# Two Fourier layers with normalisation and channel mixing over image batches

A Trainium2 kernel in raw Bass, and a series of changes to it. Each change is traced through the code, then its result is given.

`pass_1` takes each image to its low Fourier modes, `norm_0` and `mix_project` scale and mix the modes and write the planes `planes_0` and `planes_1`, and `pass_2` turns the planes back into pixels. In `pass_2` the planes are loaded into `D` and relaid into `by_channel`; the tensor engine multiplies them by `waves_w`, and the scalar and vector engines store the products as fp16 parts in `high_tile` and `low_tile`, two tiles of 16 units each. For each tile `fill_tiles` issues seven copies from the GpSimd queue that rearrange partitions into `low_tile` and the zeroed `tile_0`. The tensor engine then runs 64 steps per image, 32 per tile, reading one unit of the tiles at each step. Semaphore counts alone tie the engines together: `tiles_cleared` for the memsets, `col_taken` for the columns, and `tiles_filled`, 112 per call, for the copies.

## The inputs

The reference program's inputs, by name, type and shape:

~~~text
x: float32 [8, 256, 256, 64]
L0_conv_conv: float32 [2, 16, 16, 64, 64]
L0_conv_skip_kernel: float32 [64, 64]
L0_conv_skip_bias: float32 [64]
L1_conv_fw1: float32 [64, 64, 32, 32, 2]
L1_conv_fw2: float32 [64, 64, 32, 32, 2]
L1_conv_W: float32 [64, 64]
L1_conv_b: float32 [64]
~~~

## The kernel

This version passes the check below. Parts that the changes do not touch are left out, as marked.

~~~python
from contextlib import ExitStack
import numpy as np
import concourse.bass as bass
from concourse import mybir
F32 = mybir.dt.float32
F16 = mybir.dt.float16
ALU = mybir.AluOpType
ACT = mybir.ActivationFunctionType
AX = mybir.AxisListType
N = 256
C = 64
P = 128
HALVES = N // P
K0 = 16
K1 = 32
EPS = 1e-5
CW = 16
QUADS = 4
ROW_W = 8
TURN_C = 4
COLUMN_K = 8
KC = 4
OH = C // 2
class Memory:
    def __init__(self, nc):
        self.nc, self.stack = nc, ExitStack()
    def sb(self, name, shape, dt=F32):
        return self.stack.enter_context(self.nc.sbuf_tensor(name, shape, dt))
    def ps(self, name, shape, dt=F32):
        return self.stack.enter_context(self.nc.psum_tensor(name, shape, dt))
    def sem(self, name):
        return self.stack.enter_context(self.nc.semaphore(name))
    def __enter__(self):
        return self
    def __exit__(self, *e):
        return self.stack.__exit__(*e)
def pass_1(nc, B, x, modes, lent, gram, constants, rows_dft, cols_dft, eye):
    with Memory(nc) as m:
# ... lines 39 to 63 left out
        STEPS = P // CW
        HALF_STEPS = 2 * STEPS
        TURN_STEPS = C // (2 * TURN_C)
        def modes_of(b, i, last):
            image = modes[:, b:b + 1] if last else modes[:, bass.ds(b, 1), :, :, :]
            return image.rearrange("p o (j i a) r y -> p i a (o j) (r y)", i=2, a=COLUMN_K // 2)[:, i]
        def turn_bank(b, s, i):
            if b is LAST and s % 2:
                return row_ps[i][:, :, :].rearrange("p w c -> p (w c)").rearrange("p (c n) -> p c n", n=P)
            return turn_ps[i][:, :, :]
        LAST = B - 1
        def images(eng, image):
            image(0, 0, False, False)
            with eng.Fori(0, (B - 2) // 2) as n:
                image(2 * n + 1, 1, True, False)
                image(2 * n + 2, 0, True, False)
            image(B - 1, 1, True, True)
        @block.sync
        def _(sp):
            with sp.Fori(0, B) as b:
                for t in range(STEPS):
                    for i in range(QUADS):
                        hh, blk = divmod(i, 2)
                        sp.wait_ge(low, (b * STEPS + t) * QUADS + i + 1)
                        sp.dma_start(
                            stage[t % 2][i][:, :, :],
                            x[bass.ds(b, 1), hh * P:(hh + 1) * P, blk * P + t * CW:blk * P + (t + 1) * CW, :]
                            .rearrange("o h w c -> h (o w) c")).then_inc(landed[t % 2][i], 16)
        def next_step(b, t):
            return (b, t + 1) if t + 1 < STEPS else (b + 1, 0)
        @block.scalar
        def _(act):
            def split(b, t, i):
                act.wait_ge(landed[t % 2][i], 16 * (b * (STEPS // 2) + t // 2 + 1))
                if i == 0:
                    act.wait_ge(parts_used, b * STEPS + t + 1)
                nc.scalar.activation(parts[t % 2][:, i, :, 0:C], stage[t % 2][i][:, :, :], ACT.Copy).then_inc(high, 1)
            def take_rows(b, parity, t, lag):
                act.wait_ge(rows_ready, 2 * (b * STEPS + t) + 1)
                if t == 0 and lag:
                    act.wait_ge(turn_ready, b * 2 * TURN_STEPS)
                j = t * CW
                nc.scalar.activation(rows[parity][:, :, j:j + ROW_W], row_ps[0][:, :, :].rearrange("p w c -> p c w"),
                                     ACT.Copy).then_inc(rows_taken[0], 1)
            def take_turn(b, s):
                act.wait_ge(turn_ready, ((b + 1) * TURN_STEPS + s) * 2 + 1)
                if s == 0:
                    act.wait_ge(columns_ready, 2 * b + 1)
                c = s * 2 * TURN_C
                nc.scalar.activation(turned[:, :, c:c + TURN_C], turn_bank(b, s, 0).rearrange("p c n -> p n c"),
                                     ACT.Copy).then_inc(turn_taken[0], 1)
            def take_columns(b):
                act.wait_ge(columns_ready, 2 * b + 2)
                nc.scalar.activation(columns_out[0][:, :, :], column_ps[0][:, :, :], ACT.Copy,
                                     scale=1 / 256).then_inc(columns_taken[0], 1)
            def take_modes(b, last):
                act.wait_ge(modes_ready, 2 * b + 1)
                nc.scalar.activation(modes_of(b, 0, last), turn_ps[0][:, :, :].rearrange("p a (j y) -> p a j y", j=2),
                                     ACT.Copy).then_inc(modes_taken, 1)
# ... lines 123 to 150 left out
        def _(dve):
# ... lines 152 to 161 left out
            def split(b, t, i):
                dve.wait_ge(high, (b * STEPS + t) * QUADS + i + 1)
                v = parts[t % 2]
                nc.vector.tensor_tensor(v[:, i, :, C:2 * C], stage[t % 2][i][:, :, :], v[:, i, :, 0:C],
                                        ALU.subtract).then_inc(low, 1)
            def take_rows(b, parity, t, lag):
                dve.wait_ge(rows_ready, 2 * (b * STEPS + t) + 2)
# ... lines 169 to 180 left out
            def take_gram(b):
                dve.wait_ge(parts_used, (b + 1) * STEPS + 2)
                nc.vector.tensor_copy(gram[:, bass.ds(b, 1), :].rearrange("p o c -> p (o c)"),
                                      gram_ps[:, 0:2 * C]).then_inc(gram_taken, 1)
            def take_columns(b):
                dve.wait_ge(columns_ready, 2 * b + 3)
                nc.vector.tensor_scalar(columns_out[1][:, :, :], column_ps[1][:, :, :], 1 / 256, None,
                                        ALU.mult).then_inc(columns_taken[1], 1)
            def take_modes(b, last):
                dve.wait_ge(modes_ready, 2 * b + 2)
                nc.vector.tensor_copy(modes_of(b, 1, last), turn_ps[1][:, :, :].rearrange("p a (j y) -> p a j y", j=2)
                                      ).then_inc(modes_taken, 1)
# ... lines 193 to 221 left out
        @block.gpsimd
        def _(pool):
            for n, (dst, src) in enumerate(constants):
                pool.dma_start(dst, src).then_inc(constants_landed if n else rows_dft_landed, 16)
            pool.wait_ge(constants_landed, 16 * (len(constants) - 1))
        @block.tensor
        def _(pe):
            def row_products(b, t, half):
# ... lines 230 to 232 left out
                for hh in range(HALVES):
                    if half == 0:
                        pe.wait_ge(low, (b * STEPS + t) * QUADS + 2 * (hh + 1) + 2 * QUADS)
                    for p, q in ((0, 0), (0, 1), (1, 0)):
                        for blk in range(2):
# ... lines 238 to 256 left out
            def turn(b, parity, s):
                if s == 0:
                    for i in range(2):
                        pe.wait_ge(rows_taken[i], (b + 1) * STEPS + 1)
                    pe.wait_ge(modes_taken, 2 * b + 2)
                    pe.wait_ge(constants_landed, 16 * (len(constants) - 1))
                for i in range(2):
                    pe.wait_ge(turn_taken[i], b * TURN_STEPS + s + (0 if b is LAST and s >= 1 else 1))
                    for c in range(TURN_C):
                        last = nc.tensor.transpose(turn_bank(b, s, i)[:, c, :],
                                                   rows[parity][:, (2 * s + i) * TURN_C + c, :], eye[:, :])
                    last.then_inc(turn_ready, 1)
# ... lines 269 to 282 left out
            def turn_columns(b, i):
                pe.wait_ge(columns_taken[i], b + 2)
                for a in range(COLUMN_K // 2):
                    last = nc.tensor.transpose(turn_ps[i][:, a, :],
                                               columns_out[i][:, 2 * a:2 * a + 2, :].rearrange("p k c -> p (k c)"), eye[:, :])
                last.then_inc(modes_ready, 1)
# ... lines 289 to 310 left out
def fw_slot(weights, f):
    return weights[f * C:(f + 1) * C, :, :, :].rearrange("i o x y -> i o (x y)")
def fw_chunk(fw, at, part):
    return fw.rearrange("i o x y r -> i o (x y r)")[:, part * OH:(part + 1) * OH, at:at + KC * 2 * K1]
def norm_0(nc, B, gram, apply, planes_d, x1, fw, fw_first, fw_second, landed, w):
    MODES = K0 * K0
    MC = 64
    MB = 32
    XB = 8
    KH = K0 // 2
    with Memory(nc) as m:
# ... lines 322 to 330 left out
        A = m.sb("A", [P, B, C])
# ... lines 332 to 336 left out
        S = m.sb("S", [P, 2, KH, B, K0])
# ... lines 338 to 383 left out
        BANKS = MODES // MB
        PIECES = 2 * B
        def piece(t):
            b, q = divmod(t, 2)
            return x1[:, b, :, :, :].rearrange("p x r y -> p (x r y)")[:, q * 512:(q + 1) * 512]
        def pieces_of(bank):
            return range(bank * PIECES // BANKS, (bank + 1) * PIECES // BANKS)
        def plane_slots(t):
            plane, q = divmod(t, 2)
            return [plane_parts[:, plane, part, q::2, :] for part in range(2)]
        def input_modes(d, r, q):
            dst = mixed_in[d * C:(d + 1) * C, :, r, :].rearrange("p (k q y) b -> p q k y b", q=2, y=K0)[:, q]
            src = x1[q * C:(q + 1) * C, :, 0:KH, r if d == 0 else 1 - r, 0:K0].rearrange("p b k y -> p k y b")
            return dst, src, (minus_rstd if (d, r) == (1, 0) else rstd)[q * C:(q + 1) * C, :]
# ... lines 398 to 415 left out
        @block.gpsimd
        def _(pool):
            for d, other in ((0, 1), (1, 0)):
                nc.gpsimd.memset(both[d * C:(d + 1) * C, :, :, other, :], 0.0).then_inc(both_zeroed, 1)
            for d, other in ((slice(0, C), 1), (slice(C, P), 0)):
                nc.gpsimd.memset(apply[d, :, :, :, other], 0.0).then_inc(zeroed, 1)
            pool.wait_ge(rstd_ready, 1)
            for q in range(2):
                dst, src, scale = input_modes(1, 1, q)
                for k in range(KH):
                    nc.gpsimd.tensor_tensor(dst[:, k], src[:, k], scale.unsqueeze(1).to_broadcast([C, K0, B]),
                                            ALU.mult).then_inc(input_pool, 1)
            pool.wait_ge(zeroed, 2)
            pool.wait_ge(both_ready, 4)
            for d in range(2):
                half = slice(d * C, (d + 1) * C)
                for part in range(2):
                    nc.gpsimd.tensor_copy(apply[half, :, part, :, d], both[half, part, :, d, :]).then_inc(apply_ready, 1)
            pool.wait_ge(apply_ready, 4)
            for t in range(6):
                pool.wait_ge(plane_taken, 2 * (t + 1))
                high, low = plane_slots(t)
                nc.gpsimd.tensor_tensor(low, planes[t % 2][:, :, :], high, ALU.subtract).then_inc(plane_split, 1)
                plane = t // 2
                if t % 2 == 1:
                    pool.wait_ge(plane_split, t + 1)
                    for first, row, g in {0: ((0, 0, 0),), 1: ((1, K0, 0), (0, 0, 1)), 2: ((1, K0, 1),)}[plane]:
                        for part in range(2):
# ... lines 444 to 447 left out
        def _(act):
            for n in range(2):
                act.wait_ge(var_ready, n + 1)
                nc.scalar.activation(std[:, :], var[:, :], ACT.Sqrt).then_inc(std_ready, 1)
                if n == 1:
# ... lines 453 to 458 left out
                    break
                def high(t):
                    nc.scalar.activation(xm_parts[t % 2][:, 0, :], piece(t), ACT.Copy, scale=1 / 16).then_inc(xm_high, 1)
                high(0)
# ... lines 463 to 487 left out
        def _(dve):
            count = [0]
            def step(ins):
                count[0] += 1
                ins.then_inc(chain, 1)
                dve.wait_ge(chain, count[0])
# ... lines 494 to 572 left out
            def flat(t):
                return t[:, :, :, :, :].rearrange("p r x b y -> p (r x b y)")
# ... lines 575 to 595 left out
            for d in range(2):
                nc.vector.tensor_scalar(sums[d * C:(d + 1) * C, 0, :], x1[0:C, :, 0, 0, 0], 1 / N, None,
                                        ALU.mult).then_inc(sums_ready, 1)
            nc.vector.tensor_scalar(sums[:, 1, :], cross_sum[:, :], 2 / N / N, None, ALU.mult).then_inc(sums_ready, 1)
            norm(1)
            nc.vector.scalar_tensor_tensor(out=x1[0:C, :, 0, 0, 0], in0=means[0:C, 0, :], scalar=float(-N),
                                           in1=x1[0:C, :, 0, 0, 0], op0=ALU.mult, op1=ALU.add).then_inc(centered, 1)
            dve.wait_ge(centered, 1)
            for b in range(5):
                v = x1[:, b, :, :, :].rearrange("p x r y -> p (x r y)")
                nc.vector.tensor_scalar(v, v, rstd[:, b:b + 1], None, ALU.mult).then_inc(x1_ready[0], 1)
        @block.tensor
        def _(pe):
# ... lines 609 to 678 left out
ROWS = ROWS_1 + 2 * K0 - 1
# ... lines 680 to 684 left out
def spread(j, n):
    return slice(j, j + 8 * (n - 1) + 1, 8)
PARTS_IN = 8
def relay_part(copy, D, by_channel, n):
    part = slice(n * C // PARTS_IN, (n + 1) * C // PARTS_IN)
    v = by_channel[:, part, :]
    for dst, src in ((v[:, :, S1], D[:, SIN_1:ROWS_1, part]), (v[:, :, C1_AGAIN], D[:, COS_1 + 1:SIN_1, part]),
                     (v[:, :, C0], D[:, COS_0:SIN_0, part]), (v[:, :, S0], D[:, SIN_0:ROWS, part])):
        copy(dst, src.rearrange("p k c -> p c k"))
    copy(v[:, :, C1_FIRST], D[:, COS_1, part])
    return copy(v.rearrange("p c (a e) -> p c a e", e=8)[:, :, :, 4:6],
                D[:, COS_1 + 1:SIN_1, part].rearrange("p (a e) c -> p c a e", e=2))
PROJECT_SCALE = 1.0 / (N * float(np.sqrt(np.float32(N * (N // 2 + 1)))))
def mix_project(nc, B, x1, fw, weights, landed, planes_1, w):
    SL = 2
    MG = K1 // 4
    R = 2 * 2 * B
    PASSES = C // OH
    CHUNKS_1 = K1 // KC
    CHUNK_STEPS = PASSES * KC
    STEPS = CHUNKS_1 * CHUNK_STEPS
    LOADS = CHUNKS_1 * PASSES
    BANKS = 4
    FLUSH = 8
    HB = B // 2
    def x_of(f, slot):
        chunk, k = divmod(slot, KC)
        return slot if f == 0 else K1 - KC - chunk * KC + k
    def slot_of(f, k):
        if f == 0:
            return k
        chunk = (k - 1) // KC
        return chunk * KC + chunk * KC + KC - k
    def terms(k):
        return [f for f in range(2) if f == 0 and k < K1 or f == 1 and k > 0]
    def turn_at(step):
        chunk, s = divmod(step - KC - 1, CHUNK_STEPS)
        return chunk * KC + s if 0 <= chunk < CHUNKS_1 and s < KC else None
    def project_at(step):
        chunk, s = divmod(step - KC - 2, CHUNK_STEPS)
        if not 0 <= chunk < CHUNKS_1:
            return []
        return [k for k, at in ((chunk * KC, 0), (chunk * KC + 2, 2), (chunk * KC + 1, 3), (chunk * KC + 3, 4),
                                (K1 if chunk == CHUNKS_1 - 1 else None, 4)) if at == s and k is not None]
    order = [k for step in range(STEPS + 8) for k in project_at(step)]
    number = {k: n for n, k in enumerate(order)}
    def rows_of(blk):
        return range(blk * FLUSH, min((blk + 1) * FLUSH, K1 + 1))
    def flush_at(step):
        done = [number[k] + 1 for k in project_at(step)]
        return [blk for blk in range(K1 // FLUSH + 1) if rows_done(blk) in done]
    def rows_done(blk):
        return max(number[k] for k in rows_of(blk)) + 1
    with Memory(nc) as m:
        blocks = [m.sb(f"blocks{i}", [P, 2, 2, B, K1]) for i in range(KC)]
        mixed = [m.sb(f"mixed{i}", [P, MG, 2, C]) for i in range(KC)]
        T = [m.sb(f"mix_turned{i}", [P, 2, 2, B, K1]) for i in range(KC + 1)]
# ... lines 742 to 765 left out
        def turned(slot):
            chunk, k = divmod(slot, KC)
            return T[chunk % 2 if k == 0 else k + 1]
        def load(eng, f, n):
            chunk, part = divmod(n, PASSES)
            if n >= SL:
                eng.wait_ge(ready, (n - SL + 1) * KC)
            eng.dma_start(fw_slot(weights[n % SL], f), fw_chunk(fw[f], x_of(f, chunk * KC) * 2 * K1, part)
                          ).then_inc(landed[n % SL], 16)
        def row_pieces(blk, h):
            first, end = rows_of(blk)[0], rows_of(blk)[-1] + 1
            if h == 0:
                return slice(COS_1 + first, COS_1 + end), slice(0, end - first)
            skip = 1 if first == 0 else 0
            return slice(SIN_1 + first + skip - 1, SIN_1 + end - 1), slice(skip, end - first)
        def store(eng, blk, h, signal):
            eng.wait_ge(out_high, rows_done(blk))
            eng.wait_ge(out_low, rows_done(blk))
            rows, places = row_pieces(blk, h)
            for q in range(2):
                for bh in range(2):
                    eng.dma_start(planes_1[bh, :, q, :, rows, :].rearrange("p g k c -> p g (k c)"),
                                  out[blk % 2][:, q, bh, :, h, places, :].rearrange("p g k c -> p g (k c)")
                                  ).then_inc(signal[blk % 2], 16)
        def stores_of(i):
            return 64 * len([blk for blk in range(K1 // FLUSH + 1) if blk % 2 == i])
        @block.sync
        def _(sp):
# ... lines 794 to 798 left out
            for i in range(2):
                sp.wait_ge(stored[i], stores_of(i))
        @block.gpsimd
        def _(pool):
            def place(slot):
                f = slot % KC % 2
                half = slice(f * C, (f + 1) * C)
                if slot >= KC:
                    pool.wait_ge(ready, slot // KC * CHUNK_STEPS - KC + slot % KC + 1)
                nc.gpsimd.tensor_copy(blocks[slot % KC][half, f, :, :, :].rearrange("p r b y -> p b r y"),
                                      x1[half, :, x_of(f, slot) // 2, :, :]).then_inc(placed_pool, 1)
            for i in range(KC):
                place(i)
                nc.gpsimd.memset(blocks[i][0:C, 1, :, :, :], 0.0).then_inc(zeroed_pool, 1)
            for slot in range(KC, K1):
                place(slot)
        @block.scalar
        def _(act):
# ... lines 817 to 837 left out
            for step in range(STEPS + 8):
# ... lines 839 to 842 left out
                slot = turn_at(step)
                if slot is not None:
                    take_turn(slot)
                if step % KC == KC - 1 and step // KC + SL < LOADS:
# ... lines 847 to 850 left out
        def _(dve):
            def place(slot):
                f = 1 - slot % KC % 2
                src = slice((1 - f) * C, (2 - f) * C)
                nc.vector.tensor_copy(blocks[slot % KC][f * C:(f + 1) * C, f, :, :, :].rearrange("p r b y -> p b r y"),
                                      x1[src, :, x_of(f, slot) // 2, :, :]).then_inc(placed_dve, 1)
            def take_low(k):
                blk, at = divmod(k, FLUSH)
# ... lines 859 to 878 left out
            for d in range(2):
                half = slice(d * C, (d + 1) * C)
                nc.vector.tensor_tensor(W_eye[half, :], w["W"][half, :], w["eye"][half, half], ALU.add).then_inc(table_cleared, 1)
            nc.vector.memset(table[:, :, :, :, :, :], 0.0).then_inc(table_cleared, 1)
            nc.vector.memset(first_y[:, :], 0.0).then_inc(table_cleared, 1)
            dve.wait_ge(table_cleared, 4)
            for f in range(2):
                for r in range(2):
                    for part in range(2):
                        for h in range(2):
                            half, g = slice(part * C, (part + 1) * C), (r + part + h) % 2
                            minus = (r, part) == (1, 1) if h == 0 else ((r, part) == (0, 0)) != (f == 1)
                            nc.vector.tensor_scalar(table[half, f, r, g, h, :], W_eye[half, :], -1.0 if minus else 1.0, None,
                                                    ALU.mult).then_inc(table_ready, 1)
            nc.vector.memset(first_y[:, 0::K1], 1.0).then_inc(table_ready, 1)
            nc.vector.tensor_scalar(bias_n[:, :], w["bias"][:, :], N / PROJECT_SCALE, None, ALU.mult).then_inc(table_ready, 1)
            for step in range(STEPS + 8):
                for k in project_at(step):
# ... lines 897 to 900 left out
        def _(pe):
# ... lines 902 to 922 left out
            def turn(slot):
                chunk, k = divmod(slot, KC)
                pe.wait_ge(taken, chunk * CHUNK_STEPS + KC + k + 1 + BANKS)
                for i in range(2):
                    if slot >= 1:
                        pe.wait_ge(turn_taken, 2 * (slot - 1) + i + 1)
                    for g in range(MG // 2):
                        last = nc.tensor.transpose(ps_turn[i][:, g, :],
                                                   mixed[k][:, i * MG // 2 + g, :, :].rearrange("p w o -> p (w o)"), w["eye"][:, :])
                    last.then_inc(turn_ready, 1)
# ... lines 933 to 939 left out
                    pe.wait_ge(out_low, n - 1)
                for bh in range(2):
                    pairs = [(f, r) for f in terms(k) for r in range(2)]
                    for f, r in pairs:
                        last = nc.tensor.matmul(
                            ps_out[n % 2][:, bh, :, :, :].rearrange("p g h c -> p (g h c)"),
                            turned(slot_of(f, k))[:, f, r, bh * HB:(bh + 1) * HB, :].rearrange("p b y -> p (b y)"),
                            table[:, f, r, :, :, :].rearrange("p g h c -> p (g h c)"), start=((f, r) == pairs[0]),
                            stop=((f, r) == pairs[-1] and k > 0))
                    if k == 0:
                        last = nc.tensor.matmul(ps_out[n % 2][:, bh, 0, 0, :], first_y[0:1, :], bias_n[0:1, :],
                                                start=False, stop=True)
                last.then_inc(out_ready, 1)
            for step in range(STEPS + 8):
                for k in project_at(step):
                    project(k)
                slot = turn_at(step)
                if slot is not None:
                    turn(slot)
                if step < STEPS:
                    mix(step)
WB = 128
BLOCKS = N // WB
COPIES = 7
W2 = 32
UW = 8
UNITS = W2 // UW
CHUNKS = HALVES * N // W2
U = CHUNKS * UNITS
UB = U // BLOCKS
X_SLOTS = 4
Y_SLOTS = 4
GC = 4
GROUPS_2 = C // GC
LAST_TABLES = ("eye", "waves_w", "waves_h1", "waves_h0")
TURN_GROUPS = 2
FIRST_PARTS = {"dve": (0, 2, 4, 6), "act": (1, 5), "pool": (3, 7)}
PARTS_2 = GROUPS_2 // TURN_GROUPS
TILE_SHAPE = [P, WB // UW, C, UW]
def pass_2(nc, B, x, y, apply, planes_0, planes_1, w):
    with Memory(nc) as m:
        high_tile = [m.sb(f"high_tile{t}", TILE_SHAPE, F16) for t in range(BLOCKS)]
        low_tile = [m.sb(f"low_tile{t}", TILE_SHAPE, F16) for t in range(BLOCKS)]
        tile_0 = [m.sb(f"tile_0{t}", TILE_SHAPE, F16) for t in range(BLOCKS)]
        x_in = [m.sb(f"x_in{i}", [P, W2, C]) for i in range(X_SLOTS)]
        D = m.sb("planes_in", [P, ROWS, C], F16)
        by_channel = m.sb("by_channel", [P, C, P], F16)
        turned = [m.sb(f"x_turned{i}", [P, 2, UW // 2, P], F16) for i in range(2)]
        relu = [m.sb(f"relu{i}", [P, UW, C]) for i in range(2)]
        y_out = [m.sb(f"y_out{i}", [P, W2, C]) for i in range(Y_SLOTS)]
        ps_col = [m.ps(f"ps_col{i}", [P, WB // UW, GC, UW]) for i in range(2)]
        ps_turn = [m.ps(f"ps_xt{i}", [P, UW // 2, P]) for i in range(2)]
        ps_y = [m.ps(f"ps_y{i}", [P, C, UW]) for i in range(2)]
        ps_wave = [m.ps(f"ps_wave{i}", [P, C, UW]) for i in range(2)]
        tiles_cleared = m.sem("tiles_cleared")
        planes_cleared = m.sem("planes_cleared")
        planes_landed = m.sem("planes_landed")
        first_turned = {eng: m.sem(f"first_planes_turned_{eng}") for eng in FIRST_PARTS}
        planes_turned = m.sem("planes_turned")
        col_ready = m.sem("col_ready")
        col_high = m.sem("col_high")
        col_taken = m.sem("col_taken")
        tiles_filled = m.sem("tiles_filled")
        x_landed = [m.sem(f"x_landed{i}") for i in range(X_SLOTS)]
        turn_ready = m.sem("x_turn_ready")
        turn_high = m.sem("x_turn_high")
        turn_split = m.sem("x_turn_split")
        wave_ready = m.sem("wave_ready")
        relu_ready = m.sem("relu_ready")
        y_ready = m.sem("y_ready")
        y_done = m.sem("y_done")
        y_stored = [m.sem(f"y_stored{i}") for i in range(Y_SLOTS)]
        block = m.stack.enter_context(nc.Block())
        def chunk_at(ch):
            return ch // HALVES, ch % HALVES
        def group_of(u):
            t, g = divmod(u, UB)
            return (t == 1, 1 - t, g) if g < GROUPS_2 else None
        def group_number(b, t, g):
            return (b * BLOCKS + t) * GROUPS_2 + g
        @block.sync
        def _(sp):
            def load(b, ch):
                wq, hh = chunk_at(ch)
                sp.wait_ge(turn_ready, (b * CHUNKS + ch + 1) * UNITS)
                sp.dma_start(x_in[ch % X_SLOTS][:, :, :],
                             x[bass.ds(b, 1), hh * P:(hh + 1) * P, wq * W2:(wq + 1) * W2, :]
                             .rearrange("o h w c -> h (o w) c")).then_inc(x_landed[ch % X_SLOTS], 16)
            def image(b, last):
                for ch in range(CHUNKS):
# ... lines 1030 to 1034 left out
                    if ch + X_SLOTS < CHUNKS:
                        load(b, ch + X_SLOTS)
                    elif not last:
                        load(b + 1, ch + X_SLOTS - CHUNKS)
            for i in range(Y_SLOTS):
# ... lines 1040 to 1042 left out
                load(0, n)
            for b in range(B):
                image(b, b == B - 1)
            for i in range(Y_SLOTS):
                sp.wait_ge(y_stored[i], 16 * B * CHUNKS // Y_SLOTS + 1)
        def columns_of(v, g):
            return v[:, :, g * GC:(g + 1) * GC, :].rearrange("p k c w -> p k (c w)")
        def column_bank(b, t, g):
            if (b, t) == (0, 0) and g % 4 >= 2:
                return ps_wave[g % 2][:, :, :].rearrange("p (k c) w -> p k c w", c=GC)
            return ps_col[g % 2]
        @block.gpsimd
        def _(pool):
            def load_planes(b):
                if b == 1:
                    for eng, mine in FIRST_PARTS.items():
                        pool.wait_ge(first_turned[eng], len(mine))
                elif b > 1:
                    pool.wait_ge(planes_turned, PARTS_2 * (b - 1))
                bh, at = b // 4, b % 4 * K1
                pool.dma_start(D[:, 0:ROWS_1, :].rearrange("p k c -> p (k c)"),
                             planes_1[bh, at:at + K1].rearrange("y q g k c -> (y q g) (k c)")).then_inc(planes_landed, 16)
                pool.dma_start(D[0:4 * K0, ROWS_1:, :].rearrange("p k c -> p (k c)"),
                             planes_0[b].rearrange("y q g k c -> (y q g) (k c)")).then_inc(planes_landed, 16)
            def fill_tiles(b, t):
                pool.wait_ge(col_taken, group_number(b, t, GROUPS_2 - 1) + 3)
                high, low, zero = high_tile[t], low_tile[t], tile_0[t]
                for dst, src in ((low[C1_AGAIN], high[S1]),
                                 (zero[spread(0, K0)], high[C0]), (zero[spread(1, K0 - 1)], high[S0]),
                                 (zero[spread(2, K0)], low[C0]), (zero[spread(3, K0 - 1)], low[S0]),
                                 (zero[spread(4, K0 - 1)], high[spread(8, K0 - 1)]), (zero[spread(5, K0 - 1)], high[S0])):
                    pool.dma_start(dst, src).then_inc(tiles_filled, 16)
            load_planes(0)
            nc.gpsimd.memset(tile_0[0][:, :, :, :], 0.0).then_inc(tiles_cleared, 1)
            pool.wait_ge(planes_cleared, 1)
            pool.wait_ge(planes_landed, 32)
            for n in FIRST_PARTS["pool"]:
                relay_part(nc.gpsimd.tensor_copy, D, by_channel, n).then_inc(first_turned["pool"], 1)
            nc.gpsimd.memset(tile_0[1][:, :, :, :], 0.0).then_inc(tiles_cleared, 1)
            pool.wait_ge(tiles_cleared, BLOCKS)
            fill_tiles(0, 0)
            for b in range(1, B):
                fill_tiles(b - 1, 1)
                load_planes(b)
                pool.wait_ge(planes_landed, 32 * (b + 1))
                pool.wait_ge(col_ready, group_number(b - 1, BLOCKS - 1, GROUPS_2 - 1) + 1)
                for n in range(PARTS_2):
                    relay_part(nc.gpsimd.tensor_copy, D, by_channel, n).then_inc(planes_turned, 1)
                fill_tiles(b, 0)
            fill_tiles(B - 1, 1)
        @block.scalar
        def _(act):
            def columns(b, t, g):
                act.wait_ge(col_ready, group_number(b, t, g) + 1)
                nc.scalar.activation(columns_of(high_tile[t], g),
                                     column_bank(b, t, g)[:, :, :, :].rearrange("p k c w -> p k (c w)"), ACT.Copy, scale=1 / 16).then_inc(col_high, 1)
            def split(b, u):
                act.wait_ge(turn_ready, b * U + u + 1 + X_SLOTS * UNITS)
                act.wait_ge(y_ready, b * U + u + 1)
                nc.scalar.activation(turned[u % 2][:, 0, :, :], ps_turn[u % 2][:, :, :], ACT.Copy).then_inc(turn_high, 1)
            def image(b, last):
                for u in range(U):
                    if u + 1 < U:
                        split(b, u + 1)
                    elif not last:
                        split(b + 1, 0)
                    act.wait_ge(wave_ready, b * U + u + 1)
# ... lines 1110 to 1112 left out
                    if group_of(u):
                        ahead, t, g = group_of(u)
                        if not ahead:
                            columns(b, t, g)
                        elif not last:
                            columns(b + 1, t, g)
            def copy(dst, src):
                return nc.scalar.activation(dst, src, ACT.Copy)
            act.sem_inc(relu_ready, 2)
            act.wait_ge(planes_cleared, 1)
# ... lines 1123 to 1131 left out
        def _(dve):
# ... lines 1133 to 1135 left out
            def columns(b, t, g):
                dve.wait_ge(col_high, group_number(b, t, g) + 1)
                nc.vector.scalar_tensor_tensor(out=columns_of(low_tile[t], g), in0=column_bank(b, t, g)[:, :, :, :].rearrange("p k c w -> p k (c w)"),
                                               scalar=1 / 16, in1=columns_of(high_tile[t], g),
                                               op0=ALU.mult, op1=ALU.subtract).then_inc(col_taken, 1)
            def split(b, u):
                dve.wait_ge(turn_high, b * U + u + 1)
                v = turned[u % 2]
                nc.vector.tensor_tensor(v[:, 1, :, :], ps_turn[u % 2][:, :, :], v[:, 0, :, :],
                                        ALU.subtract).then_inc(turn_split, 1)
            def image(b, last):
                for u in range(U):
                    if u + 1 < U:
                        split(b, u + 1)
                    elif not last:
                        split(b + 1, 0)
                    ch, j = divmod(u, UNITS)
                    if group_of(u):
                        ahead, t, g = group_of(u)
                        if not ahead:
                            columns(b, t, g)
                        elif not last:
                            columns(b + 1, t, g)
                    if j == 0:
                        dve.wait_ge(y_stored[ch % Y_SLOTS], b * (16 * CHUNKS // Y_SLOTS) + 16 * (ch // Y_SLOTS) + 1)
                    dve.wait_ge(relu_ready, b * U + u + 3)
                    dve.wait_ge(y_ready, b * U + u + 3)
                    nc.vector.scalar_tensor_tensor(out=y_out[ch % Y_SLOTS][:, j * UW:(j + 1) * UW, :],
                                                   in0=ps_y[u % 2][:, :, :].rearrange("p c w -> p w c"), scalar=1 / 16,
                                                   in1=relu[u % 2][:, :, :],
                                                   op0=ALU.mult, op1=ALU.add).then_inc(y_done, 1)
            nc.vector.memset(D[4 * K0:, ROWS_1:, :], 0.0).then_inc(planes_cleared, 1)
            dve.wait_ge(planes_cleared, 1)
            dve.wait_ge(planes_landed, 32)
            for g in range(GROUPS_2):
                for n in {0: (0, 2), 2: (4,), 6: (6,)}.get(g, ()):
                    relay_part(nc.vector.tensor_copy, D, by_channel, n).then_inc(first_turned["dve"], 1)
                columns(0, 0, g)
            split(0, 0)
            for b in range(B):
                image(b, b == B - 1)
        @block.tensor
        def _(pe):
            pe.sem_inc(turn_ready, X_SLOTS * UNITS)
            pe.sem_inc(y_ready, 2)
            def turn(b, u):
                ch, j = divmod(u, UNITS)
                if j == 0:
                    pe.wait_ge(x_landed[ch % X_SLOTS], 16 * (b * (CHUNKS // X_SLOTS) + ch // X_SLOTS + 1))
                pe.wait_ge(turn_split, b * U + u + 1)
                for k in range(UW // 2):
                    at = j * UW + 2 * k
                    last = nc.tensor.transpose(ps_turn[u % 2][:, k, :], x_in[ch % X_SLOTS][:, at:at + 2, :]
                                               .rearrange("p w c -> p (w c)"), w["eye"][:, :])
                last.then_inc(turn_ready, 1)
            def columns(b, t, g):
                if (b, t) != (0, 0):
                    pe.wait_ge(col_taken, group_number(b, t, g) + 1)
                elif g >= 4:
                    pe.wait_ge(col_taken, g - 1)
                if t == 0 and g % TURN_GROUPS == 0:
                    n = g // TURN_GROUPS
                    if b == 0:
                        for eng, mine in FIRST_PARTS.items():
                            if n in mine:
                                pe.wait_ge(first_turned[eng], mine.index(n) + 1)
                    else:
                        pe.wait_ge(planes_turned, PARTS_2 * (b - 1) + n + 1)
                for c in range(GC):
                    for q in range(2):
                        last = nc.tensor.matmul(column_bank(b, t, g)[:, :, c, :], by_channel[:, g * GC + c, :],
                                                w["waves_w"][:, q, t * WB:(t + 1) * WB], start=(q == 0), stop=(q == 1))
                last.then_inc(col_ready, 1)
            def image(b, last):
                for u in range(U):
                    ch, j = divmod(u, UNITS)
                    wq, hh = chunk_at(ch)
                    t = u // UB
                    w0 = wq * W2 + j * UW - t * WB
                    high, low, zero = (v[t][:, w0 // UW, :, :] for v in (high_tile, low_tile, tile_0))
                    if u + 1 < U:
                        turn(b, u + 1)
                    elif not last:
                        turn(b + 1, 0)
                    if u % UB == 0:
                        pe.wait_ge(tiles_filled, 16 * COPIES * (b * BLOCKS + t + 1))
                    pe.wait_ge(relu_ready, b * U + u + 1)
                    for q, v in enumerate((high, low)):
                        mm = nc.tensor.matmul(ps_wave[u % 2][:, :, :], w["waves_h1"][:, hh, q, :], v,
                                              start=(q == 0), stop=(q == 1))
                    mm.then_inc(wave_ready, 1)
                    pe.wait_ge(y_done, b * U + u + 1)
                    nc.tensor.matmul(ps_y[u % 2][:, :, :], w["waves_h0"][:, hh, :], zero, start=True, stop=False)
                    if group_of(u):
                        ahead, tt, g = group_of(u)
                        if not ahead:
                            columns(b, tt, g)
                        elif not last:
                            columns(b + 1, tt, g)
                    pe.wait_ge(turn_split, b * U + u + 3)
                    for k in range(UW // 2):
                        for n, (p, q) in enumerate(((0, 0), (0, 1), (1, 0))):
                            mm = nc.tensor.matmul(
                                ps_y[u % 2][:, :, 2 * k:2 * k + 2], turned[u % 2][:, p, k, :],
                                apply[:, bass.ds(b, 1), q, :, :].rearrange("p o c w -> p (o c) w"),
                                start=False, stop=(n == 2 and k == UW // 2 - 1))
                    mm.then_inc(y_ready, 1)
            for g in range(GROUPS_2):
                columns(0, 0, g)
            turn(0, 0)
            for b in range(B):
                image(b, b == B - 1)
def dft_constants():
    def parts(a):
        hi = a.astype(np.float16)
        return np.stack([hi, (a - hi).astype(np.float16)], -2)
    def angle(n, k):
        return 2 * np.pi * ((n[:, None] * k[None, :]) % N) / N
    t = {}
    n = np.arange(N)
    a = angle(n, np.arange(K1))
    cos, sin = np.cos(a), np.sin(a)
    e = np.concatenate([cos, -sin], 1)
    t["rows_dft"] = parts(e.reshape(HALVES, P, 2 * K1).transpose(1, 0, 2))
    e = np.stack([np.concatenate([cos, -sin], 1), np.concatenate([sin, cos], 1)], 1)
    t["cols_dft"] = e.reshape(HALVES, P, 2, 2 * K1).transpose(1, 0, 2, 3).astype(np.float32)
    a = angle(np.arange(K1), n)
    weight = np.where(np.arange(K1) > 0, 2.0, 1.0)[:, None]
    e = np.concatenate([weight * np.cos(a), -weight * np.sin(a)], 0)
    t["waves_w"] = parts(np.stack([e, e], 0).reshape(2, 2, K1, N).transpose(2, 0, 1, 3).reshape(P, N))
    k = np.arange(K1 + 1)
    a = angle(k, n).reshape(K1 + 1, HALVES, P)
    rows = parts(np.concatenate([np.cos(a), -np.sin(a[1:])], 0))
    high, low = rows[:, :, 0], rows[:, :, 1]
    e = np.zeros((P, HALVES, 2, P), np.float16)
    e[C1_FIRST] = high[COS_1][:, None]
    e.reshape(P // 8, 8, HALVES, 2, P)[:, 4:6] = high[COS_1 + 1:SIN_1].reshape(P // 8, 2, HALVES, 1, P)
    e[S1] = high[SIN_1:][:, :, None]
    e[C1_AGAIN, :, 0], e[C1_AGAIN, :, 1] = low[COS_1 + 1:SIN_1], low[SIN_1:]
    t["waves_h1"] = e
    high, low = (np.concatenate([v[:K0], v[SIN_1:SIN_1 + K0 - 1]], 0) for v in (high, low))
    e = np.zeros((P, HALVES, P), np.float16)
    for j in (0, 2):
        e[spread(j, K0)], e[spread(j + 1, K0 - 1)] = high[:K0], high[K0:]
    e[spread(4, K0 - 1)], e[spread(5, K0 - 1)] = low[1:K0], low[K0:]
    t["waves_h0"] = e
    eye = np.eye(P, dtype=np.float32)
# ... lines 1283 to 1285 left out
    c = np.arange(P)
    same = (c[:, None] % C == c[None, :] % C)
    t["sum_parts"] = np.stack([same, 2 * same], 1).astype(np.float32)
    t["pair_mean"] = (((c[:, None] % C // 2) == (c[None, :] % C) // 2) * 0.25).astype(np.float32)
    return t
def two_fourier_layers(nc, x, conv, skip_kernel, skip_bias, fw1, fw2, W, bias, y, tables):
    B = x.shape[0]
    scratch = {}
    for name, shape, dt in (("planes_0", (B, K0, 2, 2, ROWS - ROWS_1, C), F16),
                            ("planes_1", (2, P, 2, 2, ROWS_1, C), F16)):
        scratch[name] = nc.dram_tensor(name, shape, dt, kind="Internal").ap()
# ... lines 1297 to 1324 left out
def kernel(x, L0_conv_conv, L0_conv_skip_kernel, L0_conv_skip_bias, L1_conv_fw1, L1_conv_fw2, L1_conv_W, L1_conv_b):
# ... lines 1326 to 1331 left out
    def take(name, a, kind="ExternalInput"):
        a = np.ascontiguousarray(a)
        arrays[name] = a
        return nc.dram_tensor(name, a.shape, mybir.dt.from_np(a.dtype), kind=kind).ap()
    args = [take(f"in_{name}", a) for name, a in given.items()]
    tables = {name: take(f"table_{name}", a) for name, a in dft_constants().items()}
    y = nc.dram_tensor("out_y", np.shape(x), F32, kind="ExternalOutput").ap()
# ... lines 1339 to 1341 left out
~~~

## The check

Each version is built for the chip and then run in the instruction-level simulator with its race detector on. The run must end, and the outputs must be finite and agree with the reference within bounds. A version can fail by a data race (a PSUM bank conflict among them), a semaphore race, a deadlock, NaN or inf, wrong values, a read of memory that it has not written, or a refusal by the build. The simulator fills memory that was never written with NaN and refuses most reads of bytes that still belong to an earlier tile.

## Change 1, to the kernel above

~~~diff
--- before.py
+++ after.py
@@ -961,6 +961,7 @@
 WB = 128
 BLOCKS = N // WB
 COPIES = 7
+FIRST_UNITS = 4
 W2 = 32
 UW = 8
 UNITS = W2 // UW
@@ -1064,23 +1065,22 @@
                              planes_1[bh, at:at + K1].rearrange("y q g k c -> (y q g) (k c)")).then_inc(planes_landed, 16)
                 pool.dma_start(D[0:4 * K0, ROWS_1:, :].rearrange("p k c -> p (k c)"),
                              planes_0[b].rearrange("y q g k c -> (y q g) (k c)")).then_inc(planes_landed, 16)
-            def fill_tiles(b, t):
+            def fill_tiles(b, t, units=slice(0, WB // UW)):
                 pool.wait_ge(col_taken, group_number(b, t, GROUPS_2 - 1) + 3)
-                high, low, zero = high_tile[t], low_tile[t], tile_0[t]
+                high, low, zero = (v[t][:, units, :, :] for v in (high_tile, low_tile, tile_0))
                 for dst, src in ((low[C1_AGAIN], high[S1]),
                                  (zero[spread(0, K0)], high[C0]), (zero[spread(1, K0 - 1)], high[S0]),
                                  (zero[spread(2, K0)], low[C0]), (zero[spread(3, K0 - 1)], low[S0]),
                                  (zero[spread(4, K0 - 1)], high[spread(8, K0 - 1)]), (zero[spread(5, K0 - 1)], high[S0])):
                     pool.dma_start(dst, src).then_inc(tiles_filled, 16)
             load_planes(0)
-            nc.gpsimd.memset(tile_0[0][:, :, :, :], 0.0).then_inc(tiles_cleared, 1)
             pool.wait_ge(planes_cleared, 1)
             pool.wait_ge(planes_landed, 32)
             for n in FIRST_PARTS["pool"]:
                 relay_part(nc.gpsimd.tensor_copy, D, by_channel, n).then_inc(first_turned["pool"], 1)
-            nc.gpsimd.memset(tile_0[1][:, :, :, :], 0.0).then_inc(tiles_cleared, 1)
             pool.wait_ge(tiles_cleared, BLOCKS)
-            fill_tiles(0, 0)
+            fill_tiles(0, 0, slice(0, FIRST_UNITS))
+            fill_tiles(0, 0, slice(FIRST_UNITS, WB // UW))
             for b in range(1, B):
                 fill_tiles(b - 1, 1)
                 load_planes(b)
@@ -1165,6 +1165,8 @@
                                                    in1=relu[u % 2][:, :, :],
                                                    op0=ALU.mult, op1=ALU.add).then_inc(y_done, 1)
             nc.vector.memset(D[4 * K0:, ROWS_1:, :], 0.0).then_inc(planes_cleared, 1)
+            nc.vector.memset(tile_0[0][:, :, :, :], 0.0).then_inc(tiles_cleared, 1)
+            nc.vector.memset(tile_0[1][:, :, :, :], 0.0).then_inc(tiles_cleared, 1)
             dve.wait_ge(planes_cleared, 1)
             dve.wait_ge(planes_landed, 32)
             for g in range(GROUPS_2):
@@ -1217,8 +1219,10 @@
                         turn(b, u + 1)
                     elif not last:
                         turn(b + 1, 0)
-                    if u % UB == 0:
-                        pe.wait_ge(tiles_filled, 16 * COPIES * (b * BLOCKS + t + 1))
+                    if (b, u) == (0, 0):
+                        pe.wait_ge(tiles_filled, 16 * COPIES)
+                    elif u % UB == 0 or (b, u) == (0, HALVES * FIRST_UNITS):
+                        pe.wait_ge(tiles_filled, 16 * COPIES * (b * BLOCKS + t + 2))
                     pe.wait_ge(relu_ready, b * U + u + 1)
                     for q, v in enumerate((high, low)):
                         mm = nc.tensor.matmul(ps_wave[u % 2][:, :, :], w["waves_h1"][:, hh, q, :], v,
~~~

The change moves the `tile_0` memsets to the vector engine, splits the first `fill_tiles` into two unit ranges counted on `tiles_filled`, and adapts the tensor engine's waits. Two things are to be checked: whether `tiles_cleared` orders both memsets before any copy into `tile_0`, and whether `tiles_filled` at `16 * COPIES` means that all seven copies of the first `FIRST_UNITS` units have landed.

The two vector-engine memsets each raise `tiles_cleared` by 1, and the GpSimd memsets are gone. `pool.wait_ge(tiles_cleared, BLOCKS)` asks for 2, so it needs both, and every copy of `fill_tiles` is issued behind it. This place holds.

Each of the first two calls issues seven copies, and all 14 end in `.then_inc(tiles_filled, 16)`. The second call's one wait is `col_taken` at 15 + 3 = 18, which the first call has already passed, so its copies can go out while the first seven are still in flight. At unit 0 the tensor engine runs `pe.wait_ge(tiles_filled, 16 * COPIES)`, 112, while up to 224 can arrive.

The Trainium skill, page "DMA: Bandwidth & Descriptors", states that the 16 DMA engines finish independently and each posts its own +1. Eight engines that have run through all 14 copies give 8 × 14 = 112 while the other eight have posted nothing. The wait can therefore pass with parts of units 0 to 3 not landed: it is met by different sets of increments, a semaphore race.

Verdict: it fails with a semaphore race.

Result: the version failed with a semaphore race.

~~~text
SemaphoreRace: PE (I-17900) waits for semaphore $190 tiles_filled >= 112, which can be met by Pool (I-10393) (incremented it to 16), Pool (I-10394) (incremented it to 32), Pool (I-10395) (incremented it to 48), Pool (I-10396) (incremented it to 64), Pool (I-10397) (incremented it to 80), Pool (I-10398) (incremented it to 96), Pool (I-10399) (incremented it to 112) and also by Pool (I-10398) (incremented it to 96), Pool (I-10399) (incremented it to 112), Pool (I-10401) (incremented it to 128), Pool (I-10402) (incremented it to 144), Pool (I-10403) (incremented it to 160), Pool (I-10404) (incremented it to 176), Pool (I-10405) (incremented it to 192): on hardware the wait may pass after either.
~~~

## Change 2, to the kernel above

~~~diff
--- before.py
+++ after.py
@@ -961,6 +961,7 @@
 WB = 128
 BLOCKS = N // WB
 COPIES = 7
+FIRST_UNITS = 4
 W2 = 32
 UW = 8
 UNITS = W2 // UW
@@ -999,6 +1000,7 @@
         col_ready = m.sem("col_ready")
         col_high = m.sem("col_high")
         col_taken = m.sem("col_taken")
+        first_filled = m.sem("first_tiles_filled")
         tiles_filled = m.sem("tiles_filled")
         x_landed = [m.sem(f"x_landed{i}") for i in range(X_SLOTS)]
         turn_ready = m.sem("x_turn_ready")
@@ -1064,23 +1066,22 @@
                              planes_1[bh, at:at + K1].rearrange("y q g k c -> (y q g) (k c)")).then_inc(planes_landed, 16)
                 pool.dma_start(D[0:4 * K0, ROWS_1:, :].rearrange("p k c -> p (k c)"),
                              planes_0[b].rearrange("y q g k c -> (y q g) (k c)")).then_inc(planes_landed, 16)
-            def fill_tiles(b, t):
+            def fill_tiles(b, t, units=slice(0, WB // UW), signal=None):
                 pool.wait_ge(col_taken, group_number(b, t, GROUPS_2 - 1) + 3)
-                high, low, zero = high_tile[t], low_tile[t], tile_0[t]
+                high, low, zero = (v[t][:, units, :, :] for v in (high_tile, low_tile, tile_0))
                 for dst, src in ((low[C1_AGAIN], high[S1]),
                                  (zero[spread(0, K0)], high[C0]), (zero[spread(1, K0 - 1)], high[S0]),
                                  (zero[spread(2, K0)], low[C0]), (zero[spread(3, K0 - 1)], low[S0]),
                                  (zero[spread(4, K0 - 1)], high[spread(8, K0 - 1)]), (zero[spread(5, K0 - 1)], high[S0])):
-                    pool.dma_start(dst, src).then_inc(tiles_filled, 16)
+                    pool.dma_start(dst, src).then_inc(signal or tiles_filled, 16)
             load_planes(0)
-            nc.gpsimd.memset(tile_0[0][:, :, :, :], 0.0).then_inc(tiles_cleared, 1)
             pool.wait_ge(planes_cleared, 1)
             pool.wait_ge(planes_landed, 32)
             for n in FIRST_PARTS["pool"]:
                 relay_part(nc.gpsimd.tensor_copy, D, by_channel, n).then_inc(first_turned["pool"], 1)
-            nc.gpsimd.memset(tile_0[1][:, :, :, :], 0.0).then_inc(tiles_cleared, 1)
             pool.wait_ge(tiles_cleared, BLOCKS)
-            fill_tiles(0, 0)
+            fill_tiles(0, 0, slice(0, FIRST_UNITS), first_filled)
+            fill_tiles(0, 0, slice(FIRST_UNITS, WB // UW))
             for b in range(1, B):
                 fill_tiles(b - 1, 1)
                 load_planes(b)
@@ -1165,6 +1166,8 @@
                                                    in1=relu[u % 2][:, :, :],
                                                    op0=ALU.mult, op1=ALU.add).then_inc(y_done, 1)
             nc.vector.memset(D[4 * K0:, ROWS_1:, :], 0.0).then_inc(planes_cleared, 1)
+            nc.vector.memset(tile_0[0][:, :, :, :], 0.0).then_inc(tiles_cleared, 1)
+            nc.vector.memset(tile_0[1][:, :, :, :], 0.0).then_inc(tiles_cleared, 1)
             dve.wait_ge(planes_cleared, 1)
             dve.wait_ge(planes_landed, 32)
             for g in range(GROUPS_2):
~~~

The change moves the `tile_0` memsets to the vector engine and splits the first `fill_tiles` into two unit ranges, the first counted on a new semaphore `first_filled`. Two things are to be checked: whether the tensor engine's reads of the first `FIRST_UNITS` units are ordered after the copies that raise `first_filled`, and whether `tiles_cleared` orders both memsets before any copy into `tile_0`.

The first call issues seven copies for units 0 to 3 on `first_filled`, then the second issues seven for units 4 to 15 on `tiles_filled`, all from GpSimd. Before unit 0 the tensor engine still runs `pe.wait_ge(tiles_filled, 16 * COPIES * (b * BLOCKS + t + 1))`, which is 112. `fill_tiles(0, 1)` cannot help to meet it: that call waits for `col_taken` at 34, and its columns are issued by the tensor engine after this wait. All 7 × 16 increments must come from the second call.

The Trainium skill, page "DMA: Bandwidth & Descriptors", states that for a GpSimd DMA all 16 engines post a +1, that an engine consumes descriptors in ring order, and that the +1 lands only after every earlier write of that engine. Each engine's increments for the second call thus land behind its writes for the first. At 112 units 0 to 3 have landed too, without a wait on `first_filled`.

Both memsets are vector-engine instructions adding 1 each; `pool.wait_ge(tiles_cleared, BLOCKS)` needs 2 and precedes every copy, so that order holds.

Verdict: it passes the check.

Result: the version passed the check.

## Change 3, on top of change 2

~~~diff
--- before.py
+++ after.py
@@ -1220,7 +1220,9 @@
                         turn(b, u + 1)
                     elif not last:
                         turn(b + 1, 0)
-                    if u % UB == 0:
+                    if (b, u) == (0, 0):
+                        pe.wait_ge(first_filled, 16 * COPIES)
+                    elif u % UB == 0 or (b, u) == (0, HALVES * FIRST_UNITS):
                         pe.wait_ge(tiles_filled, 16 * COPIES * (b * BLOCKS + t + 1))
                     pe.wait_ge(relu_ready, b * U + u + 1)
                     for q, v in enumerate((high, low)):
~~~

The change makes the tensor engine wait on `first_filled` at the first unit of the first image, and on `tiles_filled` also at unit `HALVES * FIRST_UNITS` of that image. Two things are to be checked: whether every unit read before `HALVES * FIRST_UNITS` lies within the copies counted by `first_filled`, and whether each `tiles_filled` threshold equals the copies issued on it up to the tile read.

Steps 0 to 3 belong to chunk 0 and steps 4 to 7 to chunk 1; both chunks have `wq` 0, so `w0` is 0, 8, 16, 24 in each and `w0 // UW` is 0 to 3. Step 8 is chunk 2 with `wq` 1, `w0` 32 and unit 4. `fill_tiles(0, 0, slice(0, FIRST_UNITS), first_filled)` copies exactly units 0 to 3 with seven copies of 16. Nothing else raises `first_filled`, so 112 means that all seven have landed.

`tiles_filled` receives 112 from the second call, units 4 to 15, and 112 from each later call. At step 8 of image 0 the threshold is 112, the second call alone: `fill_tiles(0, 1)` waits for `col_taken` at 34, which needs the group that the tensor engine issues at step 15. At step 32 it is 224, and `fill_tiles(1, 0)` needs columns issued from step 32 on, behind that wait. In general `b * BLOCKS + t + 1` is the number of calls on `tiles_filled` up to the tile read. Steps 8 to 31 read units 4 to 15, behind the wait at step 8.

Verdict: it passes the check.

Result: the version passed the check.

## Change 4, on top of change 3

~~~diff
--- before.py
+++ after.py
@@ -1079,9 +1079,9 @@
             pool.wait_ge(planes_landed, 32)
             for n in FIRST_PARTS["pool"]:
                 relay_part(nc.gpsimd.tensor_copy, D, by_channel, n).then_inc(first_turned["pool"], 1)
+            nc.gpsimd.memset(tile_0[1][:, :, :, :], 0.0).then_inc(tiles_cleared, 1)
             pool.wait_ge(tiles_cleared, BLOCKS)
-            fill_tiles(0, 0, slice(0, FIRST_UNITS), first_filled)
-            fill_tiles(0, 0, slice(FIRST_UNITS, WB // UW))
+            fill_tiles(0, 0)
             for b in range(1, B):
                 fill_tiles(b - 1, 1)
                 load_planes(b)
~~~

The change adds a GpSimd memset of `tile_0[1]` that raises `tiles_cleared`, and replaces the two partial first calls of `fill_tiles` by one call with default arguments. Two things are to be checked: whether the tensor engine's wait for `first_filled` at `16 * COPIES` can be met, and whether `tiles_cleared` at `BLOCKS` orders every memset of `tile_0` before the copies into it.

The single call `fill_tiles(0, 0)` leaves `signal` at `None`, so its seven copies raise `tiles_filled`. No call passes `first_filled` any more, and its count stays 0 while the tensor engine asks for `16 * COPIES` = 112 at step 0. That wait can never be met. A deadlock, however, shows only when every engine has stopped, and GpSimd reaches the added memset well before that.

The vector engine clears `tile_0[1]` right after `tile_0[0]`, with no wait for GpSimd. GpSimd clears the same `tile_0[1]` after waiting for `planes_cleared`, `planes_landed` and running its relay copies. `planes_cleared` is raised by the memset of `D`, which stands ahead of both vector-engine memsets of `tile_0`, so it says nothing of them. The two whole-tile writes of `tile_0[1]` are unordered, and this data race is met first.

`tiles_cleared` also gets three increments against a wait for 2, so two can satisfy it with a memset of `tile_0[1]` still open. Both writers store zeros, so the overlap alone would spare a chip's bytes; the unmet wait on `first_filled` would hang it.

Verdict: it fails with a data race.

Result: the version failed with a data race.

~~~text
RaceCondition: Single-core race (core 0)
WRITE(tile_01) without proper synchronization with prior op WRITE(tile_01) which is DVE instruction #729, but this WRITE is only synchronized with DVE instructions through #727.
Prior Instruction I-14502 : DVE Memset out=[dt.uint32@tile_01_set:[[4096, 128], [1, 4096]]] mode=Const constant=0  update:S[tiles_cleared]++1
Current Instruction I-10391 :  PL Memset out=[dt.float16@tile_01_set:[[8192, 128], [1, 8192]]] mode=Const constant=0  update:S[tiles_cleared]++1
~~~
